# A change to a kernel

A Trainium2 kernel in raw Bass for eight cores. Each change is traced through the code before it is run; then its result is given, and at the end why.

## The inputs

From the reference program:

~~~python
kernel_name = 'mk_macaron_d1_jaxref_r8_21c69f'
_drawn_inputs = setup_inputs
def setup_inputs(seed: int=0):
    np.random.seed(seed)
    _w = jnp.asarray
    def _L0_attn_setup():
        import jax, jax.numpy as jnp
        import numpy as np
        HIDDEN = 256
        HEADS = 16
        HEAD_DIM = HIDDEN // HEADS
        key = jax.random.key(seed)
        kx, kq, kk, kv, ko = jax.random.split(key, 5)
        s = 1.0 / np.sqrt(HIDDEN)
        return {'x': jax.random.normal(kx, (2, 256, HIDDEN), dtype=jnp.float32), 'Wq': jax.random.normal(kq, (HIDDEN, HIDDEN), dtype=jnp.float32) * s, 'Wk': jax.random.normal(kk, (HIDDEN, HIDDEN), dtype=jnp.float32) * s, 'Wv': jax.random.normal(kv, (HIDDEN, HIDDEN), dtype=jnp.float32) * s, 'Wo': jax.random.normal(ko, (HIDDEN, HIDDEN), dtype=jnp.float32) * s}
    _L0_attn_in = _L0_attn_setup()
    def _L0_ffn_setup():
        import jax, jax.numpy as jnp
        import numpy as np
        HID = 256
        INTER = 1024
        NEXP = 8
        TOPK = 2
        EPS = 1e-05
        def _mock_fused_moe(x, selected_experts, routing_weights, expert_weight):
            y = jnp.einsum('bsh,hd->bsd', x, expert_weight)
            scale = routing_weights.sum(axis=-1, keepdims=True)
            return y * scale
        key = jax.random.key(seed)
        ks = jax.random.split(key, 6)
        s = lambda fan_in: 1.0 / np.sqrt(fan_in)
        return {'hidden_states': jax.random.normal(ks[0], (4, 512, HID), dtype=jnp.float32), 'gate_w': jax.random.uniform(ks[1], (HID, NEXP), jnp.float32, -s(HID), s(HID)), 'up_w': jax.random.uniform(ks[2], (HID, INTER), jnp.float32, -s(HID), s(HID)), 'down_w': jax.random.uniform(ks[3], (INTER, HID), jnp.float32, -s(INTER), s(INTER)), 'expert_weight': jax.random.normal(ks[4], (HID, HID), dtype=jnp.float32), 'ln_gamma': jnp.ones((HID,), jnp.float32), 'ln_beta': jnp.zeros((HID,), jnp.float32)}
    _L0_ffn_in = _L0_ffn_setup()
    _d = {'L0_attn_x': _L0_attn_in['x'], 'L0_attn_Wq': _L0_attn_in['Wq'], 'L0_attn_Wk': _L0_attn_in['Wk'], 'L0_attn_Wv': _L0_attn_in['Wv'], 'L0_attn_Wo': _L0_attn_in['Wo'], 'L0_ffn_gate_w': _L0_ffn_in['gate_w'], 'L0_ffn_up_w': _L0_ffn_in['up_w'], 'L0_ffn_down_w': _L0_ffn_in['down_w'], 'L0_ffn_expert_weight': _L0_ffn_in['expert_weight'], 'L0_ffn_ln_gamma': _L0_ffn_in['ln_gamma'], 'L0_ffn_ln_beta': _L0_ffn_in['ln_beta']}
    _x0 = _d['L0_attn_x']
    _d['L0_attn_x'] = jax.random.normal(jax.random.fold_in(jax.random.key(seed), 1), (1, 2048, 256), dtype=_x0.dtype)
    del _x0
    return _d
def setup_inputs(seed=0):
    import zlib
    import numpy as np
    out = dict(_drawn_inputs(seed))
    spreads = {'L0_ffn_ln_gamma': (1.0, 0.2), 'L0_ffn_ln_beta': (0.0, 0.1)}
    factors = {}
    for name, (base, spread) in spreads.items():
        noise = np.random.default_rng([zlib.crc32(name.encode()), seed]).standard_normal(out[name].shape)
        drawn = base * np.exp(spread * noise) if base else spread * noise
        out[name] = jnp.asarray(drawn.astype(out[name].dtype))
    for name, factor in factors.items():
        out[name] = (out[name] * factor).astype(out[name].dtype)
    return out
~~~

## The kernel

This version passes the check below. Parts that the changes do not touch are left out, as marked.

~~~python
from contextlib import ExitStack
from concourse import mybir
F32 = mybir.dt.float32
F32R = mybir.dt.float32r
BF16 = mybir.dt.bfloat16
ALU = mybir.AluOpType
ACT = mybir.ActivationFunctionType
AX = mybir.AxisListType
CORES = 8
P = 128
S = 2048
D = 256
I = 1024
E = 8
H = 16
DH = D // H
KC = D // P
IC = I // P
CH = 512
NC = S // CH
TC = CH // P
# ... lines 22 to 30 stand in the diff
PARTS = 6 * DH
NSH = 3
NPR = 4
EPS = 1e-5
LOWEST = -3.0e38
SCALE = float(DH) ** -0.5
KB = 1024
OWNC = NC
TURN_AFTER = 3
TURN_B = 5
T0_ALONE = 12
BEFORE_T1 = 4
# ... lines 43 to 57 stand in the diff
                    for j in range(G):
                        steps.append(("max", t, G * g + j, s))
# ... lines 60 to 65 left out
        for at, g in turns:
# ... lines 67 to 69 left out
    early, late = maxima(0), maxima(1)
    def feed(rows, n, kind):
        while n > 0 and rows:
            step, t, *what = rows.pop(0)
            if step != "pause":
                add((kind, *what) if step == "max" else (step, t, *what))
            n -= step in ("max", "pause")
# ... lines 77 to 94 stand in the diff
                add(("stack", c))
            add(("v", c, j))
            if upcoming and j == 1:
                statistics("a", upcoming)
        if upcoming:
            normal_rows("a", upcoming)
# ... lines 101 to 114 left out
    for c in range(NC):
        last = c == NC - 1
        for i in range(IC):
# ... lines 118 to 126 left out
            if c == 0 and i == IC - 1:
                statistics("a", c + 1)
# ... lines 129 to 138 stand in the diff
            if j:
                add(("norm", v - 1))
            if last:
                feed(early, 1, "max0")
# ... lines 143 to 165 left out
    for j in range(TC):
# ... lines 167 to 171 left out
        if j == 0:
            normal_rows("b", NC - 1)
        if j < 3:
            feed(early, 1, "max0m")
# ... lines 176 to 184 stand in the diff
    def score(n):
        nonlocal done
        for _ in range(n):
            if done < len(steps):
                add(("s", done))
            if done >= LAG:
                add(("pv", done - LAG))
                t, g, kt = steps[done - LAG]
                if kt == CORES * (t + 1) - 1:
                    add(("acc", t, g))
                elif kt == 1 and NG * t + g:
                    add(("accT", t - (g == 0), (g - 1) % NG))
                elif (t, g, kt) == (1, 0, 3):
                    add(("attT", 0))
                elif (t, g, kt) == (1, 0, 5):
                    add(("proj", 0))
            done += 1
    score(T0_ALONE)
    for _ in range((NG * CORES - T0_ALONE) // 2):
        score(2)
        feed(late, 1, "max1")
    feed(late, BEFORE_T1, "max1")
    for _ in range(NG * CORES):
        score(1)
        feed(late, 1, "max1")
        score(1)
    feed(late, len(late), "max1")
    score(LAG)
# ... lines 213 to 231 left out
ORDER, STEPS = make_order()
def numbered(*kinds):
    found = [e for e in ORDER if e[0] in kinds]
    return {e: n for n, e in enumerate(found)}
# ... lines 236 to 257 stand in the diff
        def tiny(name, shape, dt=F32):
            nonlocal small
            size = 4 if dt == F32 else 2
            for k in shape[1:]:
                size *= k
# ... lines 263 to 271 stand in the diff
        sd = tiny("sd", [P, TC])
        rs = tiny("rs", [P, TC])
        stat2 = tiny("stat2", [P, 6])
        mv2 = tiny("mv2", [P, 2, 2])
# ... lines 276 to 280 left out
        mxp = tiny("mxp", [P, OT, H, OT])
# ... lines 282 to 296 left out
        xT = [[at(f"xT{b}{k}", 56.0625 + 8 * b + 4 * k, [P, KC, CH], F32R) for k in range(2)] for b in range(2)]
# ... lines 298 to 305 left out
        wp = [[at(f"wp{m}{k}", 118.0625 + 4 * m + 2 * k, [P, KC, D], F32R) for k in range(2)] for m in range(3)]
# ... lines 307 to 310 left out
        raw_d = at("raw_d", 148.0625, [P, IC, D], F32)
        raw_g = at("raw_g", 156.0625, [P, KC, YW], F32)
        raw_w = at("raw_w", 158.1875, [P, 3, KC, D], F32)
        hT_own = [at(f"hT_own{k}", 140.0625 + 8 * k, [P, IC, OWN], F32R) for k in range(2)]
# ... lines 315 to 322 stand in the diff
        sums = at("sums", 204.5625, [P, G, P], F32)
        att = at("att", 201.0625, [P, D], F32)
        attT = at("attT", 203.5625, [P, KC, P], F32)
        ident16 = at("ident16", 206.5625, [P, P], BF16)
        mrow = at("mrow", 206.8125, [NSH * G, P], BF16)
        ones = at("ones", 204.5625, [P - PARTS, CH], BF16)
        K = K_early + K_late
        ps = ctx.enter_context(nc.psum_tensor("ps", [P, 8, CH], F32))
        k_parts_d = nc.dram_tensor("k_parts_d", (KC, 3, P, S), BF16).ap()
        q_parts_d = nc.dram_tensor("q_parts_d", (KC, 3, P, OWN), BF16).ap()
# ... lines 333 to 358 stand in the diff
        m_loaded = sem("m_loaded")
        acc_zeroed = sem("acc_zeroed")
        qk_done, exp_done, pv_done = (sem(n) for n in ("qk_done", "exp_done", "pv_done"))
        acc_out, acc_turned, att_ready, att_turned, attT_ready = (
# ... lines 363 to 369 stand in the diff
            return P * tiles_of(c)
        def hidden(c):
            return hT_own if c == OWNC else hT
        def diagonal(e):
            t, g, kt = STEPS[e]
            return kt >= CORES * t
        SPLIT_FFN = 3 + TC
        STACK = 16 * 3 * KC
        def shared_free(event):
            n = SHARED[event]
            if not n:
                return None
# ... lines 382 to 388 stand in the diff
            if kind == "accT":
                return att_ready, NG * what[0] + what[1] + 1
            if kind == "attT":
# ... lines 392 to 395 left out
        def bank_of(event):
            return 6 + MOE_RING[event] % 2 if event in MOE_RING else 2 + UP_RING[event] % 2
        def ring_free(ring, event):
            n = ring[event]
            if n < 2:
                return None
            kind, *what = next(e for e, m in ring.items() if m == n - 2)
            if kind == "up":
                return relu_done, IC * what[0] + what[1] + 1
            if kind == "k":
                return rest_done, KC * what[0] + what[1] + 1
            if kind in ("max0", "max0m"):
                return max0_free, MAX0[(kind, *what)] + 1
            if kind == "moe":
                return moe_scaled, what[0] + 1
            if kind == "s":
# ... lines 412 to 427 stand in the diff
                             up_w.rearrange("(c p) n -> p c n", p=P)[:, :, k * half:(k + 1) * half]).then_inc(loaded, 16)
# ... lines 429 to 440 stand in the diff
            def stack(dst, first, src, repeat, done):
                r = first
                for part in range(3):
                    n = 3 - part
                    if repeat:
                        rows = src[part:part + 1].broadcast_to([n, *src.shape[1:]])
                    else:
                        rows = src[0:n].rearrange("a (d h) s -> (a d) h s", h=H)
                    sp.dma_start(dst[r:r + n * DH // KC], rows).then_inc(done, 16)
                    r += n * DH // KC
            for event in ORDER:
# ... lines 452 to 465 stand in the diff
                        if c == 0:
                            sp.wait_ge(w_hi, SPLIT_FFN + 3)
                            sp.wait_ge(w_lo, SPLIT_FFN + 3)
                        if c >= 2:
                            sp.wait_ge(y_done, NT)
# ... lines 471 to 474 left out
                    sp.wait_ge(part_l, KC * c + w + 1)
                    chunk = k_parts_d[:, :, :, c * CH:(c + 1) * CH]
                    sp.dma_start(chunk[w].rearrange("a d s -> d a s"), parts[:, w]).then_inc(parts_stored[w], 16)
                elif kind == "stack":
                    c = what[0]
# ... lines 480 to 486 stand in the diff
                    for w in range(KC):
                        sp.dma_start(tile[w].rearrange("a d s -> d a s"), q_parts[:, :, w]).then_inc(q_parts_stored, 16)
                elif kind == "q_stack":
                    t = what[0]
                    tile = q_parts_d[:, :, :, t * P:(t + 1) * P]
                    sp.wait_ge(q_parts_stored, 16 * KC * (t + 1))
# ... lines 493 to 501 left out
            for j in range(OT):
                sp.wait_ge(x_done, NT + j + 1)
                sp.dma_start(out[j * P:(j + 1) * P, :], x_own[:, j, :]).then_inc(out_stored, 16)
            sp.wait_ge(out_stored, 16 * OT)
        @block.gpsimd
        def _(gp):
            count = [0]
            def link(ins):
                count[0] += 1
                ins.then_inc(pool, 1)
                gp.wait_ge(pool, count[0])
# ... lines 513 to 521 stand in the diff
                c, j = chunk_of(v)
                gp.wait_ge(gb_ready, 2)
                nc.gpsimd.tensor_tensor(x_tile(c, j), x_tile(c, j), bet[:], ALU.add).then_inc(x_beta, 1)
            for event in ORDER:
                kind, *what = event
                if kind == "up":
                    c, i = what
                    u = IC * c + i
                    gp.wait_ge(relu_done, u + 1)
                    if u >= 2:
                        gp.wait_ge(lo_done, u - 1)
                    r = relu[:, u % 2, 0:width(c)]
# ... lines 534 to 554 stand in the diff
                    t, g = what
                    n = NG * t + g
                    gp.wait_ge(top_ready, n + 1)
                    if n:
                        gp.wait_ge(top_turned, n)
# ... lines 560 to 565 left out
        def _(act):
            def weight_hi(dst, src, loaded, n):
                act.wait_ge(loaded, n)
                nc.scalar.copy(dst, src).then_inc(w_hi, 1)
            def square(c, u):
                act.wait_ge(relu_done, u + 1)
                if u % IC == 0 and c:
                    act.wait_ge(y_done, TC * c)
# ... lines 574 to 576 left out
                nc.scalar.activation(sd[:, 0:n], mv[:, 0:n, 1], ACT.Sqrt, bias=eps_t[:, 0:1]).then_inc(sd_ready, 1)
            def turned_hi(event):
# ... lines 579 to 586 stand in the diff
            for event in ORDER:
                kind, *what = event
# ... lines 589 to 631 left out
                elif kind == "k":
# ... lines 633 to 637 left out
                    nc.scalar.copy(parts[:, n % 2, 0], ps[:, bank_of(event), :]).then_inc(part_h, 1)
                elif kind == "k2":
                    n = KC * what[0] + what[1]
                    act.wait_ge(rest_done, n + 1)
                    nc.scalar.copy(parts[:, n % 2, 1], rest[:, n % 2]).then_inc(part_m, 1)
                elif kind == "v":
                    c, j = what
                    t = TC * c + j
                    act.wait_ge(vj_done, t + 1)
# ... lines 647 to 671 stand in the diff
                    if e >= NPR:
                        act.wait_ge(pv_done, e - NPR + 1)
                    nc.scalar.activation(pr[:, e % NPR, :, q0:P], ps[:, bank_of(event), :].rearrange("p (j q) -> p j q", j=G)[:, :, q0:P],
# ... lines 675 to 691 left out
        def _(v_):
# ... lines 693 to 697 left out
            def weight_lo(dst, src, hi, n):
                v_.wait_ge(w_hi, n)
                nc.vector.tensor_tensor(dst, src, hi.bitcast(F32), ALU.subtract).then_inc(w_lo, 1)
            stats_count = [0]
            def ln_stats(part, c, j):
                if part == "b":
                    v_.wait_ge(x_done, TC * c + j + 1)
                elif c == OWNC:
                    v_.wait_ge(x2_ready, j + 1)
# ... lines 707 to 713 stand in the diff
                v_.wait_ge(stats_done, stats_count[0])
                for j in range(tiles_of(c)):
                    last = nc.vector.bn_aggr(mv[:, j], stat[:, j])
                last.then_inc(mv_ready, 1)
            def ln_rows(part, c):
# ... lines 719 to 726 left out
                for j in range(n):
                    last = nc.vector.tensor_scalar(xn[:, j], x_tile(c, j), mv[:, j, 0:1], rs[:, j:j + 1], ALU.subtract, ALU.mult)
# ... lines 729 to 740 left out
            def masked_max(scores, first, w, dst):
                return nc.vector.tensor_tensor_reduce(scores, scores, mask[:, first:first + w], 1.0, LOWEST, ALU.add, ALU.max, dst)
            nc.vector.memset(eps_t[:], EPS).then_inc(eps_ready, 1)
            for event in ORDER:
# ... lines 745 to 765 left out
                elif kind == "up":
# ... lines 767 to 777 left out
                    if c == 0 and i == 3:
                        v_.wait_ge(gb_loaded, 32)
# ... lines 780 to 789 stand in the diff
                    k = v % 2
                    v_.wait_ge(moe_done, v + 1)
                    link(nc.vector.max(top8[:], ps[:, bank_of(event), D:YW]))
                    nc.vector.tensor_tensor(route[:, k:k + 1], top8[:, 0:1], top8[:, 1:2], ALU.add).then_inc(route_ready, 1)
                elif kind == "down":
# ... lines 795 to 798 left out
                    nc.vector.tensor_tensor(y[:, k], ps[:, 4 + Y_RING[event] % 2, 0:D], moe[:, k], ALU.add).then_inc(y_summed, 1)
# ... lines 800 to 807 left out
                elif kind == "norm":
# ... lines 809 to 815 left out
                    xt = x_tile(c, j)
                    nc.vector.scalar_tensor_tensor(xt, yh[:, k], rs2[:, k:k + 1], xt, ALU.mult, ALU.add).then_inc(x_done, 1)
                elif kind == "k":
                    n = KC * what[0] + what[1]
                    v_.wait_ge(part_h, n + 1)
# ... lines 821 to 827 stand in the diff
                        v_.wait_ge(q_part_l, t)
                    nc.vector.tensor_tensor(q_rest[:], ps[:, 0, 0:KC * P].rearrange("p (k n) -> p k n", k=KC), q_parts[:, 0],
                                            ALU.subtract).then_inc(q_rest_done, 1)
                elif kind in ("max0", "max0m"):
# ... lines 832 to 838 stand in the diff
                    n = MAX1[event]
                    v_.wait_ge(max1_full, n + 1)
                    b = 2 + 2 * (n % 2)
                    scores = ps[:, b:b + 2, :].rearrange("p a n -> p (a n)")
# ... lines 843 to 849 stand in the diff
                    last = [(n, e) for e, n in (MAX1 if t else MAX0).items() if e[1] == G * g + G - 1 and e[2] == 1][0]
                    v_.wait_ge(max1_free if t else max0_free, last[0] + 1)
                    nc.vector.tensor_reduce(mcol[:, t, G * g:G * g + G], mxp[:, t, G * g:G * g + G, :], AX.X, ALU.max).then_inc(top_ready, 1)
                elif kind == "mturn":
# ... lines 854 to 857 left out
                    nc.vector.tensor_copy(mrow[:], ps[0:NSH * G, 0, 0:P]).then_inc(mrow_ready, 1)
# ... lines 859 to 861 left out
                elif kind == "accT":
# ... lines 863 to 869 left out
                    nc.vector.tensor_tensor(att[:, G * DH * g:G * DH * (g + 1)].rearrange("p (j d) -> p j d", j=G), heads[:, :, 0:DH],
                                            inv[:].rearrange("p (j a) -> p j a", a=1).broadcast_to([P, G, DH]), ALU.mult).then_inc(att_ready, 1)
# ... lines 872 to 878 stand in the diff
            def wait(what):
                if what:
                    pe.wait_ge(*what)
            def turn(event):
# ... lines 883 to 885 left out
                if bank == 0:
                    wait(shared_free(event))
                elif TURN[event] > 1:
                    pe.wait_ge(xT_lo, TURN[event] - 1)
                for j in range(OT):
                    for k in range(KC):
                        mm = nc.tensor.transpose(ps[:, bank, k * OWN + P * j:k * OWN + P * j + P], xn[:, OT * h + j, P * k:P * k + P], ident[:])
                mm.then_inc(turned, 1)
            def product(dst, lhs, rhs, chunks):
                n = 0
                for k in chunks:
                    for a, b in ((0, 0), (0, 1), (1, 0)):
                        mm = nc.tensor.matmul(dst, lhs(a, k), rhs(b, k), start=(n == 0), stop=(n == 3 * len(chunks) - 1))
                        n += 1
                return mm
            def turned_rows(c):
                n = TURN[("turn", "a", c, tiles_of(c) // OT - 1)] + 1
                pe.wait_ge(xT_hi, n)
                pe.wait_ge(xT_lo, n)
            def normed_rows(c):
                n = TURN[("turn", "b", c, 1)] + 1
                pe.wait_ge(xT_hi, n)
                pe.wait_ge(xT_lo, n)
            pe.wait_ge(consts_ready, 1)
            for event in ORDER:
# ... lines 911 to 940 left out
                elif kind in ("down0", "down"):
# ... lines 942 to 947 left out
                    for i in range(IC // 2) if kind == "down0" else range(IC // 2, IC):
# ... lines 949 to 953 left out
                        for m, (a, b) in enumerate(((0, 0), (0, 1), (1, 0))):
                            mm = nc.tensor.matmul(ps[:, 4 + Y_RING[ring] % 2, 0:D], hid[a][:, i, P * j:P * j + P], wd[b][:, i, :],
# ... lines 956 to 958 left out
                elif kind == "k":
# ... lines 960 to 962 left out
                    if (c, w) == (0, 0):
                        pe.wait_ge(w_hi, SPLIT_FFN + 3)
                        pe.wait_ge(w_lo, SPLIT_FFN + 3)
                    wait(ring_free(UP_RING, event))
                    xt = xT[c % 2]
                    product(ps[:, bank_of(event), :], lambda a, k: wp[1][a][:, k, P * w:P * w + P], lambda b, k: xt[b][:, k, :],
                            range(KC)).then_inc(pj_done, 1)
                elif kind == "v":
                    c, j = what
                    wait(ring_free(Y_RING, event))
# ... lines 973 to 991 stand in the diff
                        pe.wait_ge(q_cleared, 1)
# ... lines 993 to 996 left out
                    wait(ring_free(ring_of(event), event))
                    nc.tensor.matmul(ps[:, bank_of(event), :], Q[:, 0, h, :], K[s][:, h, :], start=True, stop=True).then_inc(max0_full, 1)
                elif kind == "max1":
                    h, s = what
                    n = MAX1[event]
                    if n == 0:
                        pe.wait_ge(q_stacked[1], STACK)
# ... lines 1004 to 1010 stand in the diff
                            pe.wait_ge(ones_loaded[c], 16)
                    if n >= 2:
                        pe.wait_ge(max1_free, n - 1)
                    for c in range(2):
                        mm = nc.tensor.matmul(ps[:, 2 + 2 * (n % 2) + c, :], Q[:, 1, h, :], K[2 * s + c][:, h, :], start=True, stop=True)
                    mm.then_inc(max1_full, 1)
                elif kind == "mturn":
# ... lines 1018 to 1024 stand in the diff
                elif kind == "s":
                    e = what[0]
                    t, g, kt = STEPS[e]
                    if kt == 0:
                        pe.wait_ge(m_loaded, 16 * (NG * t + g + 1))
# ... lines 1030 to 1040 stand in the diff
                                              Q[:, t, h, q0:P], start=not diagonal(e), stop=True,
                                              skip_group_check=diagonal(e))
                    mm.then_inc(qk_done, 1)
# ... lines 1044 to 1050 stand in the diff
                    if kt == 0 and NG * t + g:
                        pe.wait_ge(acc_out, NG * t + g)
                    for j in range(G):
                        mm = nc.tensor.matmul(ps[32 * j:32 * j + DH + 1, 1, P * g + q0:P * g + P], V[:, kt, G * g + j, :], pr[:, e % NPR, j, q0:P],
                                              start=(kt == 0), stop=(kt == CORES * (t + 1) - 1))
                    mm.then_inc(pv_done, 1)
                elif kind == "accT":
                    t, g = what
                    pe.wait_ge(acc_out, NG * t + g + 1)
                    wait(shared_free(event))
                    nc.tensor.transpose(ps[:, 0, 0:P], sums[:, g], ident[:]).then_inc(acc_turned, 1)
                elif kind == "attT":
# ... lines 1063 to 1065 left out
                    for k in range(KC):
                        mm = nc.tensor.transpose(ps[:, 0, P * k:P * k + P], att[:, P * k:P * k + P], ident[:])
                    mm.then_inc(att_turned, 1)
                elif kind == "proj":
# ... lines 1070 to 1073 left out
                    for k in range(KC):
                        mm = nc.tensor.matmul(ps[:, 0, 0:D], attT[:, k, :], wo[:, k, :], start=(k == 0), stop=(k == KC - 1))
                    mm.then_inc(proj_done, 1)
def kernel(L0_attn_x, L0_attn_Wq, L0_attn_Wk, L0_attn_Wv, L0_attn_Wo, L0_ffn_gate_w, L0_ffn_up_w, L0_ffn_down_w,
# ... lines 1078 to 1083 left out
    shared = {
# ... lines 1085 to 1088 left out
        "gate_w": np.ascontiguousarray(L0_ffn_gate_w),
        "up_w": np.ascontiguousarray(L0_ffn_up_w),
        "down_w": np.ascontiguousarray(L0_ffn_down_w),
        "expert_w": np.ascontiguousarray(L0_ffn_expert_weight),
# ... lines 1093 to 1103 stand in the diff
    build(nc, *args, res)
    r = run_bass_kernel_spmd(nc, [{f"in_{n}": a for n, a in one.items()} for one in ins], core_ids=list(range(CORES)))
    return np.stack([r.results[k]["res"] for k in range(CORES)], axis=1).reshape(1, S, D)
~~~

## The check

Each version is built for the chip and then run in the instruction-level simulator with its race detector on. The run must end, and the outputs must be finite and agree with the reference within bounds. A version can fail by a data race, a semaphore race, a deadlock, NaN or inf, wrong values, a read of memory that it has not written, or a refusal by the build. The simulator fills memory that was never written with NaN and refuses most reads of bytes that still belong to an earlier tile.

## Change 1, to the kernel above

~~~diff
--- before.py
+++ after.py
@@ -22,9 +22,10 @@
 NT = S // P
 OWN = S // CORES
 OT = OWN // P
-QC = CH // CORES
-BLOCK = P * CORES
-BAND = P // CORES
+HALF = P * CORES
+OTHERS = CORES - 1
+TILES = HALF // P
+HOME = {(0, 0): 0, (2, 0): 1}
 G = 4
 NG = H // G
 YW = D + E
@@ -43,15 +44,19 @@
 LAG = 3
 def tiles_of(c):
     return TC if c < NC else OT
-def first_key_width(t, kt):
-    return max(0, BAND * (kt - CORES * t))
+def first_query(t, kt):
+    n = kt - TILES * t
+    return 0 if n < 1 else P * (n - 1) // OTHERS // 2 * 2
+def last_query(t, kt):
+    n = kt - TILES * t
+    return P if n < 1 else (P * n - 1) // OTHERS + 1
 def make_order():
     order = []
     add = order.append
     def maxima(t):
         steps, pieces = [], 0
         turns = []
-        together = 1 if t else 2
+        together = NG if t else 2
         for first in range(0, NG, together):
             for s in range(2):
                 for g in range(first, first + together):
@@ -77,18 +82,15 @@
             while rows and rows[0][0] not in ("max", "pause"):
                 add(rows.pop(0))
     def keys_values(c, tile=None, upcoming=None):
+        if tile is not None:
+            add(("q", tile))
         for w in range(KC):
             add(("k", c, w))
             if tile is not None and w == 0:
-                add(("qp", tile))
-        if tile == OT - 1:
-            add(("qt", tile))
-            add(("qt2", tile))
+                add(("q2", tile))
         for j in range(TC):
             if j < KC:
                 add(("k2", c, j))
-            if tile is not None and tile < OT - 1 and j < 2:
-                add((("qt", "qt2")[j], tile))
             if j == 1:
                 if tile is not None:
                     add(("q_stack", tile))
@@ -129,10 +131,12 @@
                 normal_rows("a", c + 1)
             if last:
                 feed(early, 1, "max0m")
-        if c:
-            add(("own", c - 1))
         if c and not last:
-            keys_values(c - 1, 0 if c == NC - 2 else None, c + 1)
+            keys_values(c - 1, 0 if c == 1 else None, c + 1)
+        if last:
+            add(("q", OT - 1))
+            add(("q2", OT - 1))
+            add(("q_stack", OT - 1))
         for j in range(TC):
             v = TC * c + j
             add(("moe", v))
@@ -176,9 +180,8 @@
     for h in range(KC):
         add(("turn", "b", NC - 1, h))
     add(("preexp",))
-    add(("own", NC - 1))
     add(("zero",))
-    keys_values(NC - 1, OT - 1)
+    keys_values(NC - 1)
     feed(early, len(early), "max0")
     steps = [(t, g, kt) for t in range(OT) for g in range(NG) for kt in range(CORES * (t + 1))]
     done = 0
@@ -236,22 +239,22 @@
 TURN = numbered("turn")
 LN = {e[1:3]: n for e, n in numbered("mean").items()}
 UP_RING = numbered("up", "k", "max0")
-Y_RING = numbered("down", "v", "qp")
-SHARED = {e: n for n, e in enumerate(e for e in ORDER if e[0] in ("qt", "mturn", "accT", "attT", "proj")
+Y_RING = numbered("down", "v")
+SHARED = {e: n for n, e in enumerate(e for e in ORDER if e[0] in ("q", "mturn", "accT", "attT", "proj")
                                      or e[0] == "turn" and e[3] == 0)}
 MOE_RING = numbered("moe", "max0m", "s")
 MAX0 = numbered("max0", "max0m")
 MAX1 = numbered("max1")
 MTURN = numbered("mturn")
 GROUP_END = {(t, g): n + 1 for n, (t, g, kt) in enumerate(STEPS)}
-def build(nc, x_in, core_row, wqT, wkT, wvT, woT, gate_w, up_w, down_w, expert_w, gamma, beta, out):
+def build(nc, x_in, need_col, need_row, wqT, wkT, wvT, woT, gate_w, up_w, down_w, expert_w, gamma, beta, out):
     def at(name, kb, shape, dt):
         return nc.alloc_sbuf_tensor_at(name, shape, dt, offset=16512 + int(kb * KB))
     with ExitStack() as ctx:
         def sem(name):
             return ctx.enter_context(nc.semaphore(name))
         ident = at("ident", 0, [P, P], F32)
-        mask = at("mask", 0.5, [P, BLOCK], F32)
+        mask = at("mask", 0.5, [P, HALF], F32)
         gam = at("gam", 4.5, [P, D], F32)
         bet = at("bet", 5.5, [P, D], F32)
         small = 6.5 * KB
@@ -263,9 +266,8 @@
             t = at(name, small / KB, shape, dt)
             small += -(-size // 32) * 32
             return t
-        slots = tiny("slots", [P, BAND])
-        ahead = tiny("ahead", [P, BAND], BF16)
-        row = tiny("row", [P, 1])
+        query_row = tiny("query_row", [P, 1])
+        need = tiny("need", [P, TILES])
         eps_t = tiny("eps_t", [P, 1])
         stat = tiny("stat", [P, TC, 6])
         mv = tiny("mv", [P, TC, 2])
@@ -315,8 +317,8 @@
         V = at("V", 172.0625, [P, NT, H, DH + 1], F32)
         Q = at("Q", 189.0625, [P, OT, H, P], BF16)
         x_own = at("x_own", 197.0625, [P, OT, D], F32)
-        xT_own = [at(f"xT_own{k}", 199.0625 + k, [P, KC, P], F32R) for k in range(2)]
-        q_rows = at("q_rows", 201.0625, [P, D], F32)
+        ahead = at("ahead", 199.0625, [P, TILES, P], BF16)
+        queries = at("queries", 201.0625, [P, P], F32)
         q_parts = at("q_parts", 202.0625, [P, 3, KC, P], BF16)
         q_rest = at("q_rest", 203.5625, [P, KC, P], F32)
         wo = at("wo", 52.0625, [P, KC, D], F32)
@@ -333,26 +335,26 @@
         tile_loaded = [sem(f"tile_loaded{k}") for k in range(TC)]
         x_loaded = [sem(f"x_loaded{c}") for c in range(NC)]
         wu_loaded, wu2_loaded, wd_loaded, wg_loaded = (sem(n) for n in ("wu_loaded", "wu2_loaded", "wd_loaded", "wg_loaded"))
-        wp_loaded, wo_loaded, gb_loaded, row_loaded = (sem(n) for n in ("wp_loaded", "wo_loaded", "gb_loaded", "row_loaded"))
+        wp_loaded, wo_loaded, gb_loaded, need_loaded = (sem(n) for n in ("wp_loaded", "wo_loaded", "gb_loaded", "need_loaded"))
         consts_ready, iota_ready, masks_ready = sem("consts_ready"), sem("iota_ready"), sem("masks_ready")
         w_hi, w_lo, gb_ready, eps_ready, act_own = (sem(n) for n in ("w_hi", "w_lo", "gb_ready", "eps_ready", "act_own"))
         ones_ready, v_ones, q_cleared = sem("ones_ready"), sem("v_ones"), sem("q_cleared")
         dve, pool = sem("dve"), sem("pool")
         stats_done, mv_ready, sd_ready, xn_ready = (sem(n) for n in ("stats_done", "mv_ready", "sd_ready", "xn_ready"))
-        turned, xT_hi, xT_lo, own_copied = (sem(n) for n in ("turned", "xT_hi", "xT_lo", "own_copied"))
+        turned, xT_hi, xT_lo = (sem(n) for n in ("turned", "xT_hi", "xT_lo"))
         up_done, relu_done, sq_done, hi_done, lo_done = (sem(n) for n in ("up_done", "relu_done", "sq_done", "hi_done", "lo_done"))
         moe_done, y_done, route_ready, moe_scaled, y_summed = (
             sem(n) for n in ("moe_done", "y_done", "route_ready", "moe_scaled", "y_summed"))
         mv2_ready, sd2_ready, yh_ready, x_beta, x_done = (sem(n) for n in ("mv2_ready", "sd2_ready", "yh_ready", "x_beta", "x_done"))
-        own_gathered, out_stored = sem("own_gathered"), sem("out_stored")
+        out_stored = sem("out_stored")
         pj_done, part_h, rest_done, part_m, part_l = (sem(n) for n in ("pj_done", "part_h", "rest_done", "part_m", "part_l"))
         vj_done, v_done = sem("vj_done"), sem("v_done")
         parts_stored = [sem(f"parts_stored{w}") for w in range(KC)]
         q_parts_stored = sem("q_parts_stored")
         k_stacked = [sem(f"k_stacked{c}") for c in range(NC)]
         ones_loaded = [sem(f"ones_loaded{c}") for c in range(NC)]
-        qp_done, q_rows_done, q_turned, q_part_h, q_rest_done, q_part_m, q_part_l = (
-            sem(n) for n in ("qp_done", "q_rows_done", "q_turned", "q_part_h", "q_rest_done", "q_part_m", "q_part_l"))
+        q_done, q_part_h, q_rest_done, q_part_m, q_part_l = (
+            sem(n) for n in ("q_done", "q_part_h", "q_rest_done", "q_part_m", "q_part_l"))
         q_stacked = [sem(f"q_stacked{t}") for t in range(OT)]
         max0_full, max0_free, max1_full, max1_free = (sem(n) for n in ("max0_full", "max0_free", "max1_full", "max1_free"))
         top_ready, m_parts_ready, top_turned, mrow_ready = (sem(n) for n in ("top_ready", "m_parts_ready", "top_turned", "mrow_ready"))
@@ -363,7 +365,11 @@
             sem(n) for n in ("acc_out", "acc_turned", "att_ready", "att_turned", "attT_ready"))
         proj_done, x2_ready = sem("proj_done"), sem("x2_ready")
         def x_tile(c, j):
-            return x_own[:, j] if c == OWNC else x[:, c % 2, j]
+            if c == OWNC:
+                return x_own[:, j]
+            if (c, j) in HOME:
+                return x_own[:, HOME[c, j]]
+            return x[:, c % 2, j]
         def chunk_of(v):
             return min(v // TC, OWNC), v - TC * min(v // TC, OWNC)
         def width(c):
@@ -382,7 +388,7 @@
             kind, *what = next(e for e, m in SHARED.items() if m == n - 1)
             if kind == "turn":
                 return xT_lo, TURN[(kind, *what)] + 1
-            if kind == "qt":
+            if kind == "q":
                 return q_rest_done, what[0] + 1
             if kind == "mturn":
                 return mrow_ready, MTURN[(kind, *what)] + 1
@@ -412,16 +418,17 @@
                 return exp_done, what[0] + 1
             if kind == "down":
                 return y_summed, what[0] + 1
-            if kind == "v":
-                return v_done, TC * what[0] + what[1] + 1
-            return q_rows_done, what[0] + 1
+            return v_done, TC * what[0] + what[1] + 1
         block = ctx.enter_context(nc.Block())
         @block.sync
         def _(sp):
-            def rows(c):
-                return x_in[c * CH:(c + 1) * CH, :].rearrange("(t p) d -> p t d", p=P)
+            def load_rows(c):
+                first = 1 if (c, 0) in HOME else 0
+                if first:
+                    sp.dma_start(x_tile(c, 0), x_in[c * CH:c * CH + P, :]).then_inc(x_loaded[c], 16)
+                sp.dma_start(x[:, c % 2, first:], x_in[c * CH + first * P:(c + 1) * CH, :].rearrange("(t p) d -> p t d", p=P)).then_inc(x_loaded[c], 16)
             for k in range(TC):
-                sp.dma_start(x[:, 0, k, :], x_in[k * P:(k + 1) * P, :]).then_inc(tile_loaded[k], 16)
+                sp.dma_start(x_tile(0, k), x_in[k * P:(k + 1) * P, :]).then_inc(tile_loaded[k], 16)
             half = I // 2
             for k, loaded in enumerate((wu_loaded, wu2_loaded)):
                 sp.dma_start(raw_u[:, :, k * half:(k + 1) * half],
@@ -429,12 +436,13 @@
             sp.dma_start(raw_g[:, :, 0:D], expert_w.rearrange("(c p) n -> p c n", p=P)).then_inc(wg_loaded, 16)
             sp.dma_start(raw_g[:, :, D:YW], gate_w.rearrange("(c p) n -> p c n", p=P)).then_inc(wg_loaded, 16)
             sp.dma_start(raw_d[:], down_w.rearrange("(c p) n -> p c n", p=P)).then_inc(wd_loaded, 16)
-            sp.dma_start(x[:, 1], rows(1)).then_inc(x_loaded[1], 16)
+            load_rows(1)
             sp.dma_start(gam[:], gamma.rearrange("(a d) -> a d", a=1).broadcast_to([P, D])).then_inc(gb_loaded, 16)
             sp.dma_start(bet[:], beta.rearrange("(a d) -> a d", a=1).broadcast_to([P, D])).then_inc(gb_loaded, 16)
             for m, w in enumerate((wqT, wkT, wvT)):
                 sp.dma_start(raw_w[:, m], w.rearrange("(c p) n -> p c n", p=P)).then_inc(wp_loaded, 16)
-            sp.dma_start(row[:], core_row).then_inc(row_loaded, 16)
+            sp.dma_start(need[:], need_col).then_inc(need_loaded, 16)
+            sp.dma_start(mask[:], need_row.rearrange("(a k) -> a k", a=1).broadcast_to([P, HALF])).then_inc(need_loaded, 16)
             def ones_rows(c):
                 sp.wait_ge(ones_ready, 2)
                 sp.dma_start(K[c][PARTS:P], ones[:].rearrange("r (a s) -> r a s", a=1).broadcast_to([P - PARTS, H, CH])).then_inc(ones_loaded[c], 16)
@@ -452,14 +460,9 @@
                 kind, *what = event
                 if kind == "rows" and what[0] == "b":
                     c = what[1]
-                    sp.wait_ge(x_done, TC * (c + 1))
-                    for j in range(TC):
-                        q = QC * c + BAND * j
-                        sp.dma_start(x_own[q % P:q % P + BAND, q // P, :], x[0:P:CORES, c % 2, j, :]).then_inc(own_gathered, 16)
                     if c + 2 < NC:
                         sp.wait_ge(xn_ready, LN[("b", c)] + 1)
-                        sp.wait_ge(own_gathered, 16 * TC * (c + 1))
-                        sp.dma_start(x[:, c % 2], rows(c + 2)).then_inc(x_loaded[c + 2], 16)
+                        load_rows(c + 2)
                 elif kind == "k2":
                     c, w = what
                     if w == 0:
@@ -480,7 +483,7 @@
                     for half, stored in enumerate(parts_stored):
                         sp.wait_ge(stored, 16 * (c + 1))
                         stack(K[c], half * PARTS // KC, k_parts_d[half, :, :, c * CH:(c + 1) * CH], False, k_stacked[c])
-                elif kind == "qt2":
+                elif kind == "q2":
                     t = what[0]
                     sp.wait_ge(q_part_l, t + 1)
                     tile = q_parts_d[:, :, :, t * P:(t + 1) * P]
@@ -513,9 +516,9 @@
             link(nc.gpsimd.memset(ident[:], 0.0))
             nc.gpsimd.affine_select(out=ident[:], in_=ident[:], compare_op=ALU.not_equal, fill=1.0, base=0,
                                     pattern=[[-1, P]], channel_multiplier=1).then_inc(consts_ready, 1)
-            nc.gpsimd.iota(mask[:], [[1, BLOCK]], base=0, channel_multiplier=-CORES,
+            nc.gpsimd.iota(query_row[:], [[1, 1]], base=0, channel_multiplier=1,
                            allow_small_or_imprecise_dtypes=True).then_inc(iota_ready, 1)
-            nc.gpsimd.iota(slots[:], [[-CORES, BAND]], base=0, channel_multiplier=1,
+            nc.gpsimd.iota(queries[:], [[1, P]], base=0, channel_multiplier=0,
                            allow_small_or_imprecise_dtypes=True).then_inc(iota_ready, 1)
             nc.gpsimd.memset(V[:, :, :, DH:DH + 1], 1.0).then_inc(v_ones, 1)
             def beta(v):
@@ -534,21 +537,11 @@
                     nc.gpsimd.tensor_tensor(sq[:, u % 2, 0:width(c)], r, r, ALU.mult).then_inc(sq_done, 1)
                 elif kind == "moe":
                     beta(what[0])
-                elif kind == "own":
-                    c = what[0]
-                    n = TURN[("turn", "b", c, 1)] + 1
-                    gp.wait_ge(xT_hi, n)
-                    gp.wait_ge(xT_lo, n)
-                    if c >= 2:
-                        gp.wait_ge(qp_done, 1)
-                    q = QC * (c % 2)
-                    nc.gpsimd.tensor_copy(xT_own[0][:, :, q:q + QC], xT[c % 2][0][:, :, 0:CH:CORES].bitcast(F32))
-                    nc.gpsimd.tensor_copy(xT_own[1][:, :, q:q + QC], xT[c % 2][1][:, :, 0:CH:CORES].bitcast(F32)).then_inc(own_copied, 1)
                 elif kind == "k2":
                     n = KC * what[0] + what[1]
                     gp.wait_ge(part_m, n + 1)
                     nc.gpsimd.tensor_tensor(parts[:, n % 2, 2], rest[:, n % 2], parts[:, n % 2, 1], ALU.subtract).then_inc(part_l, 1)
-                elif kind == "qt2":
+                elif kind == "q2":
                     gp.wait_ge(q_part_m, what[0] + 1)
                     nc.gpsimd.tensor_tensor(q_parts[:, 2], q_rest[:], q_parts[:, 1], ALU.subtract).then_inc(q_part_l, 1)
                 elif kind == "top":
@@ -579,8 +572,6 @@
                 c, h = event[2:]
                 n = TURN[event]
                 act.wait_ge(turned, n + 1)
-                if event[1] == "a" and 2 <= c < NC:
-                    act.wait_ge(own_copied, c - 1)
                 nc.scalar.copy(xT[c % 2][0][:, :, OWN * h:OWN * h + OWN], ps[:, event[3], :].rearrange("p (k n) -> p k n", k=KC)).then_inc(xT_hi, 1)
             act.wait_ge(eps_ready, 1)
             nc.scalar.activation(scratch[:], eps_t[:], ACT.Sqrt).then_inc(act_own, 1)
@@ -647,25 +638,19 @@
                     if t == 0:
                         act.wait_ge(v_ones, 1)
                     nc.scalar.copy(V[:, t, :, 0:DH], ps[:, 4 + Y_RING[event] % 2, 0:D].rearrange("p (h d) -> p h d", h=H)).then_inc(v_done, 1)
-                elif kind == "qp":
+                elif kind == "q":
                     t = what[0]
-                    act.wait_ge(qp_done, t + 1)
-                    if t:
-                        act.wait_ge(q_turned, t)
-                    nc.scalar.copy(q_rows[:], ps[:, 4 + Y_RING[event] % 2, 0:D]).then_inc(q_rows_done, 1)
-                elif kind == "qt":
-                    t = what[0]
-                    act.wait_ge(q_turned, t + 1)
+                    act.wait_ge(q_done, t + 1)
                     if t:
                         act.wait_ge(q_parts_stored, 16 * KC * t)
                     nc.scalar.copy(q_parts[:, 0], ps[:, 0, 0:KC * P].rearrange("p (k n) -> p k n", k=KC)).then_inc(q_part_h, 1)
-                elif kind == "qt2":
+                elif kind == "q2":
                     act.wait_ge(q_rest_done, what[0] + 1)
                     nc.scalar.copy(q_parts[:, 1], q_rest[:]).then_inc(q_part_m, 1)
                 elif kind == "s":
                     e = what[0]
                     t, g, kt = STEPS[e]
-                    q0 = first_key_width(t, kt)
+                    q0 = first_query(t, kt)
                     act.wait_ge(qk_done, e + 1)
                     if e == 0:
                         act.wait_ge(lo_done, IC * NC)
@@ -707,7 +692,7 @@
                 elif c == 0:
                     v_.wait_ge(tile_loaded[j], 16)
                 else:
-                    v_.wait_ge(x_loaded[c], 16)
+                    v_.wait_ge(x_loaded[c], 32 if (c, 0) in HOME else 16)
                 stats_count[0] += 1
                 nc.vector.bn_stats(stat[:, j], x_tile(c, j)).then_inc(stats_done, 1)
             def ln_mean(part, c):
@@ -780,10 +765,13 @@
                         nc.vector.tensor_scalar(gam[:], gam[:], 0.5, None, ALU.mult).then_inc(gb_ready, 1)
                         nc.vector.tensor_scalar(bet[:], bet[:], 0.5, None, ALU.mult).then_inc(gb_ready, 1)
                     if c == 0 and i == 5:
-                        v_.wait_ge(row_loaded, 16)
+                        v_.wait_ge(need_loaded, 32)
                         v_.wait_ge(iota_ready, 2)
-                        nc.vector.tensor_scalar(mask[:], mask[:], row[:, 0:1], LOWEST, ALU.is_gt, ALU.mult).then_inc(masks_ready, 1)
-                        nc.vector.tensor_scalar(ahead[:], slots[:], row[:, 0:1], LOWEST, ALU.is_gt, ALU.mult).then_inc(masks_ready, 1)
+                        nc.vector.tensor_scalar(mask[:], mask[:], query_row[:, 0:1], LOWEST, ALU.is_gt, ALU.mult).then_inc(masks_ready, 1)
+                        for n in range(TILES):
+                            q0, q1 = first_query(0, n), last_query(0, n)
+                            nc.vector.tensor_scalar(ahead[:, n, q0:q1], queries[:, q0:q1], need[:, n:n + 1], LOWEST,
+                                                    ALU.is_lt, ALU.mult).then_inc(masks_ready, 1)
                         nc.vector.tensor_copy(ident16[:], ident[:]).then_inc(masks_ready, 1)
                 elif kind == "moe":
                     v = what[0]
@@ -821,7 +809,7 @@
                     if n >= 2:
                         v_.wait_ge(part_l, n - 1)
                     nc.vector.tensor_tensor(rest[:, n % 2], ps[:, bank_of(event), :], parts[:, n % 2, 0], ALU.subtract).then_inc(rest_done, 1)
-                elif kind == "qt":
+                elif kind == "q":
                     t = what[0]
                     v_.wait_ge(q_part_h, t + 1)
                     if t:
@@ -832,7 +820,7 @@
                     h, s = what
                     v_.wait_ge(max0_full, MAX0[event] + 1)
                     if MAX0[event] == 0:
-                        v_.wait_ge(masks_ready, 3)
+                        v_.wait_ge(masks_ready, 2 + TILES)
                     masked_max(ps[:, bank_of(event), :], CH * s, CH, mxp[:, 0, h, s:s + 1]).then_inc(max0_free, 1)
                 elif kind == "max1":
                     h, s = what
@@ -843,7 +831,7 @@
                     if s == 0:
                         last = nc.vector.tensor_reduce(mxp[:, 1, h, 0:1], scores, AX.X, ALU.max)
                     else:
-                        last = masked_max(scores, 0, BLOCK, mxp[:, 1, h, 1:2])
+                        last = masked_max(scores, 0, HALF, mxp[:, 1, h, 1:2])
                     last.then_inc(max1_free, 1)
                 elif kind == "top":
                     t, g = what
@@ -872,7 +860,7 @@
                 elif kind == "proj":
                     t = what[0]
                     v_.wait_ge(proj_done, t + 1)
-                    v_.wait_ge(own_gathered, 16 * TC * NC)
+                    v_.wait_ge(x_done, TC * NC)
                     nc.vector.tensor_tensor(x_own[:, t], ps[:, 0, 0:D], x_own[:, t], ALU.add).then_inc(x2_ready, 1)
         @block.tensor
         def _(pe):
@@ -973,19 +961,19 @@
                     xt = xT[c % 2]
                     product(ps[:, 4 + Y_RING[event] % 2, 0:D], lambda a, k: xt[a][:, k, P * j:P * j + P], lambda b, k: wp[2][b][:, k, :],
                             range(KC)).then_inc(vj_done, 1)
-                elif kind == "qp":
+                elif kind == "q":
                     t = what[0]
-                    pe.wait_ge(own_copied, 2 * (t + 1))
-                    wait(ring_free(Y_RING, event))
-                    product(ps[:, 4 + Y_RING[event] % 2, 0:D], lambda a, k: xT_own[a][:, k, :], lambda b, k: wp[0][b][:, k, :],
-                            range(KC)).then_inc(qp_done, 1)
-                elif kind == "qt":
-                    t = what[0]
-                    pe.wait_ge(q_rows_done, t + 1)
+                    c = next(c for (c, j), home in HOME.items() if home == t)
+                    normed_rows(c)
+                    if t == 0:
+                        pe.wait_ge(w_hi, SPLIT_FFN + 3)
+                        pe.wait_ge(w_lo, SPLIT_FFN + 3)
                     wait(shared_free(event))
-                    for k in range(KC):
-                        mm = nc.tensor.transpose(ps[:, 0, P * k:P * k + P], q_rows[:, P * k:P * k + P], ident[:])
-                    mm.then_inc(q_turned, 1)
+                    xt = xT[c % 2]
+                    for w in range(KC):
+                        mm = product(ps[:, 0, P * w:P * w + P], lambda a, k: wp[0][a][:, k, P * w:P * w + P],
+                                     lambda b, k: xt[b][:, k, 0:P], range(KC))
+                    mm.then_inc(q_done, 1)
                 elif kind in ("max0", "max0m"):
                     h, s = what
                     if MAX0[event] == 0:
@@ -1004,7 +992,6 @@
                         pe.wait_ge(rest_done, KC * NC)
                         pe.wait_ge(max0_free, len(MAX0))
                         pe.wait_ge(v_done, NT)
-                        pe.wait_ge(q_rows_done, OT)
                     if (h, s) == (0, 1):
                         for c in (2, 3):
                             pe.wait_ge(k_stacked[c], STACK)
@@ -1018,7 +1005,7 @@
                     t, g = what
                     pe.wait_ge(m_parts_ready, MTURN[event] + 1)
                     if MTURN[event] == 0:
-                        pe.wait_ge(masks_ready, 3)
+                        pe.wait_ge(masks_ready, 2 + TILES)
                     wait(shared_free(event))
                     nc.tensor.matmul(ps[0:NSH * G, 0, 0:P], m_parts[:].rearrange("p a h -> p (a h)"), ident16[:],
                                      start=True, stop=True).then_inc(top_turned, 1)
@@ -1030,11 +1017,13 @@
                     if g == 0 and kt % TC == 0:
                         pe.wait_ge(ones_loaded[kt // TC], 16)
                     wait(ring_free(MOE_RING, event))
-                    q0 = first_key_width(t, kt)
+                    q0 = first_query(t, kt)
                     if diagonal(e):
-                        band = ps[:, bank_of(event), :].rearrange("p (j q) -> p j q", j=G)[:, :, q0:q0 + BAND]
-                        nc.tensor.matmul(band, ident16[:], ahead[:].rearrange("p (a q) -> p a q", a=1).broadcast_to([P, G, BAND]),
-                                         start=True, stop=False, skip_group_check=True)
+                        q1 = last_query(t, kt)
+                        band = ps[:, bank_of(event), :].rearrange("p (j q) -> p j q", j=G)[:, :, q0:q1]
+                        late = ahead[:, kt - TILES * t, q0:q1].rearrange("p (a q) -> p a q", a=1)
+                        nc.tensor.matmul(band, ident16[:], late.broadcast_to([P, G, q1 - q0]), start=True, stop=False,
+                                         skip_group_check=True)
                     for j in range(G):
                         h = G * g + j
                         mm = nc.tensor.matmul(ps[:, bank_of(event), j * P + q0:j * P + P], K[kt // TC][:, h, P * (kt % TC):P * (kt % TC) + P],
@@ -1044,7 +1033,7 @@
                 elif kind == "pv":
                     e = what[0]
                     t, g, kt = STEPS[e]
-                    q0 = first_key_width(t, kt)
+                    q0 = first_query(t, kt)
                     pe.wait_ge(exp_done, e + 1)
                     if e == 0:
                         pe.wait_ge(acc_zeroed, 1)
@@ -1093,11 +1082,17 @@
         "gamma": np.ascontiguousarray(L0_ffn_ln_gamma),
         "beta": np.ascontiguousarray(L0_ffn_ln_beta),
     }
-    x = np.asarray(L0_attn_x).reshape(OWN, CORES, D)
+    x = np.asarray(L0_attn_x).reshape(S, D)
+    first = HALF - P
     ins = []
     for r in range(CORES):
-        turn = [r] + [k for k in range(CORES) if k != r]
-        ins.append({"x": np.ascontiguousarray(x[:, turn]).reshape(S, D), "core_row": np.full((P, 1), r, np.float32), **shared})
+        own = [CORES * i + r for i in range(OWN)]
+        others = [CORES * i + k for i in range(OWN) for k in range(CORES) if k != r]
+        rows = own[:P] + others[:first] + own[P:] + others[first:]
+        need = [i for i in range(P)] + [i + (k > r) for i in range(P) for k in range(CORES) if k != r]
+        need = np.array(need, np.float32)
+        ins.append({"x": np.ascontiguousarray(x[rows]), "need_col": np.ascontiguousarray(need.reshape(TILES, P).T), "need_row": need,
+                    **shared})
     nc = bacc.Bacc("TRN2", target_bir_lowering=False, num_devices=CORES)
     args = [nc.dram_tensor(f"in_{n}", a.shape, mybir.dt.from_np(a.dtype), kind="ExternalInput").ap() for n, a in ins[0].items()]
     res = nc.dram_tensor("res", (OWN, D), F32, kind="ExternalOutput").ap()
~~~

### Trace

1. The hunks, in order.
- Constants: `QC`, `BLOCK`, `BAND` go; `HALF`=1024, `OTHERS`=7, `TILES`=8 and `HOME` come in.
- `first_query`/`last_query` replace `first_key_width`; `together` becomes `NG if t else 2`.
- `keys_values`: `q`/`q2` replace `qp`/`qt`/`qt2`; `own` events go; tile 1's `q` moves into the last chunk's loop.
- Rings: `Y_RING` loses `qp`; `SHARED` takes `q` (bank 0).
- SBUF: `mask` now comes from DRAM, plus `query_row`, `need`, `ahead` at 199.0625, `queries` at 201.0625; `xT_own`, `q_rows`, `slots`, `row` go.
- Semaphores: `need_loaded` and `q_done` replace `row_loaded`, `own_copied`, `own_gathered`, `qp_done`, `q_rows_done`, `q_turned`.
- SP: `load_rows`; the gather into `x_own` goes. Pool, ACT, DVE and PE blocks follow the new names.
- Host: row order, `need_col`, `need_row`.

2. Row order and mask values. `rows = own[:P] + others[:first] + own[P:] + others[first:]` with `first` = 896. Half 0 holds global rows 0..1023 and half 1 the rest. Own tiles are 0 and 8, which is (0,0) and (2,0), as `HOME` says. Key 8i+k is visible to query 8q+r when q ≥ i + (k>r), which is exactly `need`. `need.reshape(TILES, P).T` puts key 128n+p at [p, n]. Closed.

3. Bands. n=0: 0..128. n=1: q0=0, q1=127//7+1=19; the largest need there is 18+1=19, so queries from 19 on are unmasked. n=2: q0=18, q1=37. n=7: q0=768//7=109, rounded to 108; q1=128. Queries below q0 see no key of the tile. `ahead` is written over exactly q0:q1 and read over exactly q0:q1, so no unwritten column is read. The band matmul has start=True and clears the bank's bits; the four head matmuls then add inside the band and overwrite outside it, as the Trainium skill's PSUM page states for `has_written`. Closed.

4. New SBUF names. `ahead`: 8·128·2 = 2048 bytes, 199.0625 to 201.0625. `queries`: 512 bytes to 201.5625; it shares bytes with `att`, but its last reads are in DVE's c=0, i=5 event, and DVE itself waits `masks_ready` ≥ `2 + TILES` at its first `max0` before it writes `att` in the attention part. The tiny area shrinks. `mask` and `need` are DMA-written, and DVE waits `need_loaded` 32, both transfers in full. `iota_ready` 2 covers `query_row` and `queries`. `masks_ready` totals 1+8+1 = 10, matching `2 + TILES`. Closed.

5. Does `x_own` as a home tile lose an order? `x_tile(2, 0)` is `x_own[:, 1]`, touched by nothing before its load. `x[:, 0, 1:]` is reloaded after `xn_ready` for ("b", 0). `x_loaded[2]` gets two DMAs and the reader waits 32. `proj` now waits `x_done` ≥ 16, and every update of a home tile increments `x_done`. Closed.

6. `q`. PE waits `normed_rows(c)` for c=0 and 2, the weights, and `shared_free`. The two products fill columns 0:128 and 128:256 of bank 0; the second start clears bits, not data, and the first group is finished by then. The result is the transposed query tile that `q_parts` had before. ACT waits `q_done`; DVE reads after `q_part_h`; bank 0 is released by `q_rest_done`. The emission of ("turn","b",2) before tile 1's `q` is in left-out lines, so that one placement stays open.

7. `together`. For t=1 the loops are now: `first`=0 only; s=0 with g=0..3, then s=1 with g=0..3. One `("max", t, G * g + j, s)` is appended per head. The sequence is (h,s) = (0..15, 0), 16 steps, then (0..3, 1) as steps 17..20. Formerly it was (0..3,0), (0..3,1), so group 0 was complete after 8 steps. Question: is group 0's maximum now available when the t=1 scores start?

8. Counting what is fed before t=1. `feed` pops non-max steps freely and lowers n by one for each "max" or "pause", so n bounds the number of maxima.
- `score(T0_ALONE)` emits s 0..11 with no late feed.
- `(NG * CORES - T0_ALONE) // 2` = (32−12)//2 = 10 trips, each `score(2)` and one fed step: s reaches 31, at most 10 maxima.
- `feed(late, BEFORE_T1, "max1")` adds 4: at most 14 maxima, (0..13, s=0).
- The next loop begins with `score(1)`, which adds ("s", 32). `steps` holds 4·8 = 32 entries for t=0, so STEPS[32] = (1, 0, 0).

The old order needed 8 maxima plus the turn delay, and 14 was enough. The new one needs 20.

9. What PE does at ("s", 32): `if kt == 0: pe.wait_ge(m_loaded, 16 * (NG * t + g + 1))`, i.e. m_loaded ≥ 80. The t=0 groups wait 16, 32, 48 and 64, so the fifth load belongs to group (1, 0). The line that increments `m_loaded` is left out, but the numbering gives one 16 per group.

10. What that fifth load needs. DVE at ("top", 1, 0) finds `last`, the max1 event with head `G * g + G - 1` = 3 and s=1. In the new order it is MAX1 number 19, and DVE does `wait_ge(max1_free, 20)`. `max1_free` reaches 20 only after `max1_full` reaches 20, since DVE's max1 waits `max1_full, n + 1`. `max1_full` is incremented by PE's max1 matmuls, one per event.

11. Could PE's remaining max1 matmuls run past the wait? Events 14..19 stand after ("s", 32) in `ORDER`, and PE's block walks `ORDER` in one stream with `wait_ge` on its own queue, so nothing behind the wait issues. `mturn` of (1, 0), also on PE, has to follow `top` too. So PE waits for m_loaded 80, whose chain goes back through mrow, mturn, top and max1 number 19 to PE instructions behind the wait.

12. Can the left-out lines of `maxima` rescue this? They place the turns among the steps. If `top` stood earlier than step 20, DVE would wait at it for `max1_free` 20 while its own max1 events stood behind it: still a cycle. A "pause" only lowers the number of maxima fed. `T0_ALONE`=12 and `BEFORE_T1`=4 are unchanged. No placement works, and the cycle does not depend on timing.

13. Remaining places. The max1 at (0,1) still waits `k_stacked` and `ones_loaded` for chunks 2 and 3. `max1` drops `q_rows_done`, and the Y ring banks are covered by `v_done`. t=0 keeps `together`=2, so its schedule is untouched. Nothing else closes as a fault.

14. Weighing: the mask, the own tiles and the query path hold where the lines are printed. The late maxima are reordered so that group 0 of the second query tile completes at step 20, with only 14 steps issued on PE before its first score waits for it. This is certain on every schedule. The forecast is a deadlock at the first score of t=1.

Verdict before the run: it deadlocks (chance of passing: 5 in 100).

### Result

The version deadlocked.

~~~text
DeadlockException: Deadlock detected!
simulate(): machine quiescent with 13 timeline(s) still parked — deadlock:
  Core 0: DVE waits for PE, PE waits for SP, SP waits for DVE.
  Core 0: DVE is stuck at I-2145 (TensorReduce, kernel.py:832): max1_full (Sem179) is 14 and must be >= 15. PE I-3940 (Matmult, kernel.py:1002) would add 1, but comes 10 instructions after I-3928, where PE is stuck; 17 more instructions would add to it.
  Core 0: PE is stuck at I-3928 (EventSemaphore, just before kernel.py:1029): m_loaded (Sem185) is 64 and must be >= 80. SP I-236 (DMACopy, kernel.py:501) would add 16, but SP is stuck at it; 3 more instructions would add to it.
  Core 0: SP is stuck at I-236 (DMACopy, kernel.py:501): mrow_ready (Sem184) is 
~~~

## Trying a fix

Steps 7 to 10 found it. PE, short of `m_loaded` 80 with 64, is before score 32; DVE has 14 of `max1_full`, and 18 of 32 maxima remain. The first late group now ends after maximum 20, formerly 8. Those 12 are owed by `BEFORE_T1`, which keeps the new order.

~~~diff
--- before.py
+++ after.py
@@ -41,5 +41,5 @@
 TURN_B = 5
 T0_ALONE = 12
-BEFORE_T1 = 4
+BEFORE_T1 = 16
 LAG = 3
 def tiles_of(c):
~~~

Before ("s", 32) there are now 10 + 16 = 26 fed steps: 20 for the first group and the same 6 for its turn that 14 - 8 left before. Later groups end 4 maxima apart while 8 steps are fed per group, so they stay ahead. Banks 2 to 5 are not used by the scores. The left-out placement of the turns, or a fault hidden in the attention part, is the remaining risk. Chance of passing: 84 in 100.

The patched version passed the check.

The run bears out that 26 steps before ("s", 32) suffice; no chip ran the patched version. The room of 6 for the turn rested on left-out lines and was inferred from the old counts. The patch cures the fault. It gives up an overlap: the 12 added steps, maxima or pauses, stand with no score between them. The ten-trip loop over t=0, feeding more per trip, is another place to mend.

## Why change 1 failed

The deciding rule comes from the code and the message: an engine parked at a wait issues nothing behind it. What protected these lines before the change was the order of the maxima, which completed the first late group well inside the steps fed ahead of its first score. The cycle depends on program order, not timing, so a chip would hang too; the Trainium skill's hang guide lists unsatisfiable waits as a cause.

The trace in hindsight. The forecast was right. Steps 8 to 11 decided it. DVE parks earlier than the wait of step 10, at the read of `max1` number 14, which fits the chain of step 11.

Step 5 is false in "every update of a home tile increments `x_done`": the beta addition on Pool ends in `.then_inc(x_beta, 1)`, and of the printed updates before `proj` only the one in "norm" increments `x_done`.

Step 9 rested on left-out lines for the increment of `m_loaded`; the message settles it. Step 12 argued over every placing of turns and pauses, so it needed no left-out line; the message shows that the bound of 14 was reached in full. Step 6's open placement of the turn for chunk 2 is settled by the patched version, which leaves it alone and passes. No second fault showed.

To carry over. When a change reorders the steps that an in-order engine's schedule feeds out by constants, recount how many steps stand before the first wait on their result and compare that with the step at which the result is now complete.
